# Decoder attention: softmax normalisation straight from PSUM, value products alternating between two bank pairs, next batch's layer norm and transpose moved earlier

A Trainium2 kernel in raw Bass, reviewed for correctness before it was run.

## The reference

~~~python
import numpy as np
import jax
import jax.numpy as jnp
def _softmax(x, axis=-1):
    return jax.nn.softmax(x, axis=axis)
def _gelu(x):
    return jax.nn.gelu(x, approximate=True)
def _silu(x):
    return jax.nn.silu(x)
def _sigmoid(x):
    return jax.nn.sigmoid(x)
def _layernorm(x, axis=-1, eps=1e-05):
    m = jnp.mean(x, axis=axis, keepdims=True)
    v = jnp.var(x, axis=axis, keepdims=True)
    return (x - m) / jnp.sqrt(v + eps)
def _scatter_add(tgt, idx, src, axis=0):
    return tgt.at[idx].add(src)
def _segment_sum(src, seg, n):
    return jax.ops.segment_sum(src, seg, n)
kernel_name = 'mk_decoder_preln_d1_seqx_r4_133749'
def setup_inputs(seed: int=0):
    np.random.seed(seed)
    _w = jnp.asarray
    def _rec_inputs():
        import jax
        import jax.numpy as jnp
        _rk = jax.random.key(seed)
        x = 0.0003765 + 1 * jax.random.normal(jax.random.fold_in(_rk, 1), (8, 256, 512), jnp.float32)
        _lenS = 256 - jax.random.randint(jax.random.fold_in(_rk, 7), (8,), 0, max(1, 256 // 4) + 1, jnp.int32)
        _lenS2 = 256 - jax.random.randint(jax.random.fold_in(_rk, 8), (8,), 0, max(1, 256 // 4) + 1, jnp.int32)
        _ctx_2048P = jax.random.normal(jax.random.fold_in(_rk, 11), (8, 16, 512), jnp.float32)
        _ctx_2048c = jax.random.dirichlet(jax.random.fold_in(_rk, 511), 0.3 * jnp.ones((16,), jnp.float32), (8, 256))
        _ctx_2048t = jnp.einsum('bsk,bkd->bsd', _ctx_2048c, _ctx_2048P)
        _ctx_2048t = _ctx_2048t * jax.lax.rsqrt(jnp.mean(jnp.square(_ctx_2048t)) + 1e-12) * 0.953939
        ctx_2048 = -0.000292821 + 1.00034 * (_ctx_2048t + 0.3 * jax.random.normal(jax.random.fold_in(_rk, 611), (8, 256, 512), jnp.float32))
        return (x, ctx_2048)
    x, ctx_2048 = _rec_inputs()
    def _L0_attn_setup():
        import jax, jax.numpy as jnp
        import numpy as np
        import math
        N_HEADS = 32
        N_GROUPS = 8
        D_HEAD = 64
        D_MODEL = 512
        def _rope(x):
            S, D = (x.shape[-2], x.shape[-1])
            inv_freq = 1.0 / 10000.0 ** (jnp.arange(0, D, 2, dtype=jnp.float32) / D)
            freqs = jnp.arange(S, dtype=jnp.float32)[:, None] * inv_freq[None, :]
            cos = jnp.repeat(jnp.cos(freqs), 2, axis=-1)
            sin = jnp.repeat(jnp.sin(freqs), 2, axis=-1)
            x2 = x.reshape(*x.shape[:-1], D // 2, 2)
            rot = jnp.stack([-x2[..., 1], x2[..., 0]], axis=-1).reshape(x.shape)
            return x * cos + rot * sin
        key = jax.random.key(seed)
        ks = jax.random.split(key, 6)
        hidden_states = jax.random.normal(ks[0], (2, 512, D_MODEL), dtype=jnp.float32)
        s = 0.02
        Wq = jax.random.normal(ks[1], (D_MODEL, N_HEADS * D_HEAD), dtype=jnp.float32) * s
        Wk = jax.random.normal(ks[2], (D_MODEL, N_GROUPS * D_HEAD), dtype=jnp.float32) * s
        Wv = jax.random.normal(ks[3], (D_MODEL, N_GROUPS * D_HEAD), dtype=jnp.float32) * s
        Wo = jax.random.normal(ks[4], (N_HEADS * D_HEAD, D_MODEL), dtype=jnp.float32) * s
        bo = jnp.zeros((D_MODEL,), dtype=jnp.float32)
        return {'hidden_states': hidden_states, 'Wq': Wq, 'Wk': Wk, 'Wv': Wv, 'Wo': Wo, 'bo': bo}
    _L0_attn_all = _L0_attn_setup()
    _L0_attn_in = {k: v for k, v in _L0_attn_all.items() if k in ('Wq', 'Wk', 'Wv', 'Wo', 'bo')}
    del _L0_attn_all
    def _L0_xattn_setup():
        import jax, jax.numpy as jnp
        import numpy as np
        key = jax.random.key(seed)
        k1, k2, k3, k4, k5 = jax.random.split(key, 5)
        B, D_MODEL, L = (2, 256, 512)
        HEAD_DIM = 8
        H = D_MODEL // HEAD_DIM
        return {'k': jax.random.normal(k1, (B, D_MODEL, L), dtype=jnp.float32), 'v': jax.random.normal(k2, (B, D_MODEL, L), dtype=jnp.float32), 'q': jax.random.normal(k3, (B, D_MODEL, L), dtype=jnp.float32), 'ssm_kernel': jax.random.normal(k4, (H, L), dtype=jnp.float32), 'D': jax.random.normal(k5, (H,), dtype=jnp.float32), 'head_dim': HEAD_DIM}
    _L0_xattn_all = _L0_xattn_setup()
    _L0_xattn_in = {k: v for k, v in _L0_xattn_all.items() if k in ('ssm_kernel', 'D')}
    del _L0_xattn_all
    def _L0_ffn_setup():
        import jax, jax.numpy as jnp
        import numpy as np
        GROUP_SIZE = 64
        def ternary_quant(w_fp32, g=GROUP_SIZE):
            w = w_fp32.astype(jnp.bfloat16)
            w_g = w.reshape(-1, g)
            scale = jnp.clip(jnp.mean(jnp.abs(w_g), axis=-1, keepdims=True), 1e-08, None)
            q = jnp.clip(jnp.round(w_g / scale), -1, 1)
            w_hat = (q * scale).reshape(w.shape)
            return w + jax.lax.stop_gradient(w_hat - w)
        def rms_norm(x):
            eps = jnp.finfo(x.dtype).eps.astype(jnp.float32)
            xf = x.astype(jnp.float32)
            inv = jax.lax.rsqrt(jnp.mean(xf * xf, axis=-1, keepdims=True) + eps)
            return (xf * inv).astype(x.dtype)
        key = jax.random.key(seed)
        k1, k2, k3 = jax.random.split(key, 3)
        B, S, D = (2, 512, 512)
        H = 4 * D
        x = jax.random.normal(k1, (B, S, D), dtype=jnp.float32).astype(jnp.bfloat16)
        w_gate_up = jax.random.normal(k2, (2 * H, D), dtype=jnp.float32) * 0.02
        w_proj = jax.random.normal(k3, (D, H), dtype=jnp.float32) * 0.02
        return {'x': x, 'w_gate_up': w_gate_up, 'w_proj': w_proj}
    _L0_ffn_all = _L0_ffn_setup()
    _L0_ffn_in = {k: v for k, v in _L0_ffn_all.items() if k in ('w_gate_up', 'w_proj')}
    del _L0_ffn_all
    return {'x': x, 'ctx_2048': ctx_2048, 'L0_attn_Wq': _L0_attn_in['Wq'], 'L0_attn_Wk': _L0_attn_in['Wk'], 'L0_attn_Wv': _L0_attn_in['Wv'], 'L0_attn_Wo': _L0_attn_in['Wo'], 'L0_attn_bo': _L0_attn_in['bo'], 'L0_xattn_ssm_kernel': _L0_xattn_in['ssm_kernel'], 'L0_xattn_D': _L0_xattn_in['D'], 'L0_ffn_w_gate_up': _L0_ffn_in['w_gate_up'], 'L0_ffn_w_proj': _L0_ffn_in['w_proj']}
def reference(x, ctx_2048, L0_attn_Wq, L0_attn_Wk, L0_attn_Wv, L0_attn_Wo, L0_attn_bo, L0_xattn_ssm_kernel, L0_xattn_D, L0_ffn_w_gate_up, L0_ffn_w_proj):
    import jax
    import jax.numpy as jnp
    def _L0_attn_ref(hidden_states, Wq, Wk, Wv, Wo, bo):
        import jax, jax.numpy as jnp
        import numpy as np
        import math
        N_HEADS = 32
        N_GROUPS = 8
        D_HEAD = 64
        D_MODEL = 512
        def _rope(x):
            S, D = (x.shape[-2], x.shape[-1])
            inv_freq = 1.0 / 10000.0 ** (jnp.arange(0, D, 2, dtype=jnp.float32) / D)
            freqs = jnp.arange(S, dtype=jnp.float32)[:, None] * inv_freq[None, :]
            cos = jnp.repeat(jnp.cos(freqs), 2, axis=-1)
            sin = jnp.repeat(jnp.sin(freqs), 2, axis=-1)
            x2 = x.reshape(*x.shape[:-1], D // 2, 2)
            rot = jnp.stack([-x2[..., 1], x2[..., 0]], axis=-1).reshape(x.shape)
            return x * cos + rot * sin
        N, S, _ = hidden_states.shape
        n_rep = N_HEADS // N_GROUPS
        q = (hidden_states @ Wq).reshape(N, S, N_HEADS, D_HEAD).transpose(0, 2, 1, 3)
        k = (hidden_states @ Wk).reshape(N, S, N_GROUPS, D_HEAD).transpose(0, 2, 1, 3)
        v = (hidden_states @ Wv).reshape(N, S, N_GROUPS, D_HEAD).transpose(0, 2, 1, 3)
        q = _rope(q)
        k = _rope(k)
        k = jnp.repeat(k, n_rep, axis=1)
        v = jnp.repeat(v, n_rep, axis=1)
        scores = jnp.einsum('bhsd,bhtd->bhst', q, k)
        slopes = 2.0 ** (-(jnp.arange(1, N_HEADS + 1, dtype=jnp.float32) * 8.0 / N_HEADS))
        pos = jnp.arange(S, dtype=jnp.float32)
        alibi = -jnp.abs(pos[:, None] - pos[None, :])[None] * slopes[:, None, None]
        scores = (scores + alibi[None]) / math.sqrt(D_HEAD)
        scores = 30.0 * jnp.tanh(scores / 30.0)
        causal = jnp.tril(jnp.ones((S, S), dtype=bool))
        scores = jnp.where(causal[None, None], scores, -jnp.inf)
        probs = jax.nn.softmax(scores, axis=-1)
        ctx = jnp.einsum('bhst,bhtd->bhsd', probs, v)
        ctx = ctx.transpose(0, 2, 1, 3).reshape(N, S, N_HEADS * D_HEAD)
        return ctx @ Wo + bo
    def _L0_xattn_ref(k, v, q, ssm_kernel, D, head_dim):
        import jax, jax.numpy as jnp
        import numpy as np
        B, HD, L = k.shape
        H = HD // head_dim
        fft_size = 2 * L
        k_ = k.reshape(B, H, head_dim, L)
        v_ = v.reshape(B, H, head_dim, L)
        q_ = q.reshape(B, H, head_dim, L)
        kv = jnp.einsum('bhil,bhjl->bijhl', k_, v_)
        kv_f = jnp.fft.rfft(kv, n=fft_size)
        kernel_f = jnp.fft.rfft(ssm_kernel, n=fft_size)
        y = jnp.fft.irfft(kv_f * kernel_f, n=fft_size)[..., :L]
        out = y + kv * D[None, None, None, :, None]
        out = jnp.einsum('bijhl,bhil->bjhl', out, q_)
        out = jnp.transpose(out, (0, 2, 1, 3)).reshape(B, H * head_dim, L)
        return out.astype(k.dtype)
    def _L0_ffn_ref(x, w_gate_up, w_proj):
        import jax, jax.numpy as jnp
        import numpy as np
        GROUP_SIZE = 64
        def ternary_quant(w_fp32, g=GROUP_SIZE):
            w = w_fp32.astype(jnp.bfloat16)
            w_g = w.reshape(-1, g)
            scale = jnp.clip(jnp.mean(jnp.abs(w_g), axis=-1, keepdims=True), 1e-08, None)
            q = jnp.clip(jnp.round(w_g / scale), -1, 1)
            w_hat = (q * scale).reshape(w.shape)
            return w + jax.lax.stop_gradient(w_hat - w)
        def rms_norm(x):
            eps = jnp.finfo(x.dtype).eps.astype(jnp.float32)
            xf = x.astype(jnp.float32)
            inv = jax.lax.rsqrt(jnp.mean(xf * xf, axis=-1, keepdims=True) + eps)
            return (xf * inv).astype(x.dtype)
        wq_gu = ternary_quant(w_gate_up)
        gu = jnp.einsum('bsd,hd->bsh', x, wq_gu)
        gate, up = jnp.split(gu, 2, axis=-1)
        h = jax.nn.silu(gate) * up
        hn = rms_norm(h)
        wq_p = ternary_quant(w_proj)
        return jnp.einsum('bsh,dh->bsd', hn, wq_p)
    x = x + _L0_attn_ref(_layernorm(x, axis=-1), L0_attn_Wq, L0_attn_Wk, L0_attn_Wv, L0_attn_Wo, L0_attn_bo)
    x = x + _L0_xattn_ref(ctx_2048, ctx_2048, _layernorm(x, axis=-1), L0_xattn_ssm_kernel, L0_xattn_D, 8)
    x = x + _L0_ffn_ref(_layernorm(x, axis=-1), L0_ffn_w_gate_up, L0_ffn_w_proj)
    return x
_drawn_inputs = setup_inputs
def setup_inputs(seed=0):
    import zlib
    import numpy as np
    out = dict(_drawn_inputs(seed))
    spreads = {'L0_attn_bo': (0.0, 0.1)}
    factors = {'L0_attn_Wq': 4.55, 'L0_attn_Wk': 4.544, 'L0_ffn_w_gate_up': 5.229, 'L0_ffn_w_proj': 5.222}
    for name, (base, spread) in spreads.items():
        noise = np.random.default_rng([zlib.crc32(name.encode()), seed]).standard_normal(out[name].shape)
        drawn = base * np.exp(spread * noise) if base else spread * noise
        out[name] = jnp.asarray(drawn.astype(out[name].dtype))
    for name, factor in factors.items():
        out[name] = (out[name] * factor).astype(out[name].dtype)
    return out
~~~

## The kernel before

This version passed the check below.

Parts that the change does not touch are left out, as marked.

~~~python
from contextlib import ExitStack
import concourse.bass as bass
import numpy as np
from concourse import mybir
F32 = mybir.dt.float32
F16 = mybir.dt.float16
BF16 = mybir.dt.bfloat16
I32 = mybir.dt.int32
ALU = mybir.AluOpType
ACT = mybir.ActivationFunctionType
AX_X = mybir.AxisListType.X
AX_XY = mybir.AxisListType.XY
ABSMAX = bass.bass_isa.ReduceOp.absmax
P = 128
B, S, D = 8, 256, 512
TT = S // P
DB = D // P
NH, NG, DH = 32, 8, 64
REP = NH // NG
QT, KT = NH // 2, NG // 2
KV = NG * DH
CB = NH * DH // P
CAUSAL = S + P
HM, HD = 32, 8
ND = HD // 2 + 1
WRAP = HD + ND - 1
LB = D // P
HID = 4 * D
HB = HID // P
GROUP = 64
AHEAD = 4
WQT = (2 * HID * D + D * HID) // (P * 512) // B
GUT = 2 * HID // P // B
LN_EPS = 1e-5
RMS_EPS = float(np.finfo(np.float32).eps)
ACT_SCALE = 2.0 ** 8
W_TOP = 2.0 ** 13
V_DOWN = 2.0 ** -17
SQ = 32
Q_PIECES, O_PIECES = 4, 8
CAP = 30.0
SLOPES = [float(np.float32(2.0) ** np.float32(-(h + 1) * 8.0 / NH)) for h in range(NH)]
def decoder_layer(nc, x, ctx_pairs, wq, wk, wv, wo, bo, kern, dcoef, w_gu, w_p, rope_cos, rope_sin, dist, ident, head_rows, out):
    x2_d = nc.dram_tensor("x2_scratch", (B * S, D), F32).ap()
    kpad_d = nc.dram_tensor("kernel_padded", (HM, P + D), F32).ap()
    guq_d = nc.dram_tensor("gate_up_ternary", (2 * HID, D), BF16).ap()
    pq_d = nc.dram_tensor("proj_ternary", (D, HID), BF16).ap()
# ... lines 48 to 54 left out
    with ExitStack() as stack:
        def sem(name):
            return stack.enter_context(nc.semaphore(name))
        def sb_in(where):
            return lambda name, shape, dt=F32: where.enter_context(nc.sbuf_tensor(name, shape, dt))
        sb = sb_in(stack)
        bank = stack.enter_context(nc.psum_tensor("bank", [P, 8, 512], F32))
# ... lines 62 to 151 left out
        I_K, I_V, I_Q, I_O = range(4)
# ... lines 153 to 155 left out
        W_PIECES = {
# ... lines 157 to 161 left out
        FIRST = {I_K: 0, I_V: 1, I_Q: 2, I_O: 2 + Q_PIECES}
# ... lines 163 to 188 left out
        hT_hi_done = sem("hT_hi_done")
        hT_lo_done = sem("hT_lo_done")
        k_filled = sem("k_filled")
        v_filled = sem("v_filled")
# ... lines 193 to 195 left out
        k_ready = sem("k_ready")
        v_ready = sem("v_ready")
        q_parts = sem("q_parts")
        q_ready = sem("q_ready")
        sc_filled = sem("sc_filled")
        biased = sem("biased")
        tanh_done = sem("tanh_done")
        exp_done = sem("exp_done")
        masked = sem("masked")
        pv_filled = sem("pv_filled")
        sums_copied = sem("sums_copied")
        rsum_turned = sem("rsum_turned")
        ctx_done = sem("ctx_done")
        rsum_inverted = sem("rsum_inverted")
        rsum_done = sem("rsum_done")
        ctx_hi_done = sem("ctx_hi_done")
        ctx_lo_done = sem("ctx_lo_done")
        pv_free = sem("pv_free")
        wo_filled = sem("wo_filled")
        wo_undone = sem("wo_undone")
        x2_ready = sem("x2_ready")
        x2_stored = sem("x2_stored")
        w_rounded = sem("w_rounded")
        gsum_done = sem("gsum_done")
        gstep = sem("gstep")
# ... lines 221 to 251 left out
        rms_turned = sem("rms_turned")
        mean_done = sem("mean_done")
        rms_done = sem("rms_done")
        hn_done = sem("hn_done")
        hn_hi_done = sem("hn_hi_done")
        hn_lo_done = sem("hn_lo_done")
        down_filled = sem("down_filled")
        y_done = sem("y_done")
        out_stored = sem("out_stored")
        N_ROPE, N_CONST = 3, 2
        QUANT_STORES = 16 * (1 + WQT - GUT)
        STEPS = NG + 2
        PREP_AT, TURN_AT = 3, 5
        ROUND_AT, GROUPS_AT = 5, 6
        WO_SCALED = O_PIECES // 2
        LATE = 2
        TURN = 512
        GU_TURNS = 2 * HID // TURN
        TURNS = GU_TURNS + HID // TURN
        passed = sem("passed")
        def wait_apart(eng, signal, value):
            eng.wait_ge(signal, value)
            eng.sem_inc(passed, 1)
        block = stack.enter_context(nc.Block())
        @block.sync
        def _(sp):
            def load_x(b):
                sp.dma_start(xin[:], x_t[b]).then_inc(xin_in, 16)
            def load_residual(b):
                sp.dma_start(xres[:], x_t[b]).then_inc(xres_in, 16)
            def load_ffn(b):
                sp.dma_start(wffn[:, 0:GUT, :], gu_t[b]).then_inc(wffn_in, 16)
# ... lines 284 to 290 left out
            def store_x2(b):
                sp.wait_ge(x2_ready, TT * (b + 1))
                sp.dma_start(x2_t[b], xres[:]).then_inc(x2_stored, 16)
            def load_piece(n, dst, src):
                sp.dma_start(dst, src).then_inc(w_in[n], 16)
            sp.dma_start(ident_s[:], ident).then_inc(ident_in, 16)
            load_x(0)
# ... lines 298 to 359 left out
        def _(pe):
            def split_product(dst, pairs, first, last):
                n = len(pairs)
                for k, ((lh, ll), (rh, rl)) in enumerate(pairs):
                    pe.matmul(dst, lh, rh, start=first and k == 0, stop=False)
                    pe.matmul(dst, lh, rl, start=False, stop=False)
                    mm = pe.matmul(dst, ll, rh, start=False, stop=last and k == n - 1)
                return mm
            def turn(b, i):
                pe.wait_ge(ln_done, TT * b + i + 1)
                for k in range(DB):
                    mm = pe.transpose(bank[:, i, k * P:(k + 1) * P], xin[:, i, k * P:(k + 1) * P], ident_s[:])
                mm.then_inc(t_filled, 1)
            def feature_tile(dst, col):
                return split_product(dst, [((w_hi[:, k, col:col + P], w_lo[:, k, col:col + P]), (hT_hi[:, k, :], hT_lo[:, k, :]))
                                           for k in range(DB)], True, True)
            def project_keys(b):
                pe.wait_ge(hT_lo_done, TT * (b + 1))
                for u in range(2):
                    for t in range(2):
                        mm = feature_tile(bank[:, u, t * S:(t + 1) * S], NH * DH + (2 * u + t) * P)
                    mm.then_inc(k_filled, 1)
            def project_queries(b, units):
                for u in units:
                    if u < 2:
                        pe.wait_ge(k_parts, 2 * b + u + 1)
                    else:
                        pe.wait_ge(q_parts, NG * b + u - 1)
                    for t in range(2):
                        mm = feature_tile(bank[:, u % 2, t * S:(t + 1) * S], (2 * u + t) * P)
                    mm.then_inc(q_filled, 1)
            def project_values(b, at=0):
                for i in range(TT):
                    if at == 0:
                        pe.wait_ge(q_parts, NG * (b + 1) - 1 + i)
                    mm = split_product(bank[:, at + i, :],
                                       [((hT_hi[:, k, i * P:(i + 1) * P], hT_lo[:, k, i * P:(i + 1) * P]),
                                         (w_hi[:, k, NH * DH + KV:], w_lo[:, k, NH * DH + KV:])) for k in range(DB)],
                                       True, True)
                    mm.then_inc(v_filled, 1)
            def scores(b, g):
                if g == 0:
                    pe.wait_ge(k_ready, 2 * (b + 1))
                if g % 2 == 0:
                    pe.wait_ge(q_ready, NG * b + g + 2)
                if g:
                    pe.wait_ge(biased, NG * b + g)
                for h in range(REP):
                    q = qT1[:, REP * (g // 2) + h, :]
                    pe.matmul(bank[:, 2 + h, 0:S], kz[:, g // 2, g % 2, 0:P], q, start=True, stop=True)
                    mm = pe.matmul(bank[:, 2 + h, S:CAUSAL], kz[:, g // 2, g % 2, P:S], q[:, P:S], start=True, stop=True)
                    mm.then_inc(sc_filled, 1)
            def values(b, g):
                pe.wait_ge(masked, NG * b + g + 1)
                pe.wait_ge(v_ready, TT * (b + 1))
                pe.wait_ge(pv_free, (NG + 1) * b + g + 1)
                n = g % 3
                for o in range(2):
                    dst = bank[:, 6 + o, :].rearrange("p (h s) -> p h s", h=2)
                    pe.matmul(dst, v1[:, 0, g, :], sc[:, n, o:REP:2, 0:S], start=True, stop=False)
                    mm = pe.matmul(dst[:, :, P:S], v1[:, 1, g, :], sc[:, n, o:REP:2, S:CAUSAL], start=False, stop=True)
                    mm.then_inc(pv_filled, 1)
            def output(b, i):
                if i == 0:
                    pe.wait_ge(ctx_lo_done, NG * (b + 1))
                    pe.wait_ge(pv_free, (NG + 1) * b + NG + 1)
                cols = slice(i * P, (i + 1) * P)
                mm = split_product(bank[:, 6 + i, :],
                                   [((ctx_hi[:, c, cols], ctx_lo[:, c, cols]), (wo_hi[:, c, :], wo_lo[:, c, :]))
                                    for c in range(CB)], True, True)
                mm.then_inc(wo_filled, 1)
            def attend(b, first=False, last=False):
                for step in range(STEPS):
                    if step < NG:
                        scores(b, step)
                    if step < TT and not first:
                        output(b - 1, step)
                    if step == NG and not last:
                        project_keys(b + 1)
                    if step == NG + 1 and not last:
                        project_queries(b + 1, range(0, 2))
                    if step >= 2:
                        values(b, step - 2)
                    if step == TURN_AT and not last:
                        for i in range(TT):
                            turn(b + 1, i)
                if not last:
                    project_queries(b + 1, range(2, NG))
                    project_values(b + 1)
            pe.wait_ge(ident_in, 16)
            for i in range(TT):
                turn(0, i)
            pe.wait_ge(w_lo_done, FIRST[I_K] + 1)
            project_keys(0)
            pe.wait_ge(w_lo_done, FIRST[I_V] + 1)
# ... lines 455 to 464 left out
            for i in range(TT):
                output(B - 1, i)
            def convolve(h, n):
                p = n % 2
                pe.wait_ge(kv_ready, h + 1)
                for l in range(LB):
                    dst = bank[:, 4 * p + l, :].rearrange("p (b c) -> p b c", c=HD * HD)[:, :, 0:ND * HD]
                    for m in range(l + 1):
                        d = l - m
                        mm = pe.matmul(dst, toep[:, n, d * P:(d + 1) * P], kv[:, p, m * B:(m + 1) * B, :],
                                       start=(m == 0), stop=(m == l))
                mm.then_inc(y_filled, 1)
# ... lines 477 to 559 left out
        def _(act):
# ... lines 561 to 564 left out
            def project(b, at=0):
                for i in range(TT):
                    act.wait_ge(v_filled, TT * b + i + 1)
                    act.activation(v1[:, i, :, 0:DH], bank[:, at + i, :].rearrange("p (g c) -> p g c", g=NG),
                                   ACT.Copy, scale=V_DOWN).then_inc(v_ready, 1)
            def high_weight(n, c):
                raw, hi, _ = W_PIECES[n][c]
                act.wait_ge(wscale_step, 4 * (n + 1))
                if n == I_O:
                    act.wait_ge(wo_in[c % 2], 16 * (O_PIECES // 2 + c // 2 + 1))
                    act.activation(raw, raw, ACT.Copy, scale=wscale[:, n:n + 1]).then_inc(wo_scaled, 1)
                    act.wait_ge(wo_scaled, c + 1)
                    act.copy(hi, raw).then_inc(w_hi_done, 1)
                else:
                    act.activation(hi, raw, ACT.Copy, scale=wscale[:, n:n + 1]).then_inc(w_hi_done, 1)
            def take_values(b, g, first):
                for o in range(2):
                    act.wait_ge(pv_filled, 2 * (NG * b + g) + o + 1)
                    if o == 0 and (g or not first):
                        act.wait_ge(rsum_turned, NG * b + g)
                    last = act.copy(rsum[o * DH:(o + 1) * DH], bank[DH:P, 6 + o, :])
                last.then_inc(sums_copied, 1)
                if g >= 2:
                    act.wait_ge(ctx_lo_done, NG * b + g - 1)
                elif not first:
                    act.wait_ge(x2_ready, TT * b)
                for o in range(2):
                    last = act.copy(ctx32[o * DH:(o + 1) * DH, g % 2].rearrange("p h s -> p (h s)"), bank[0:DH, 6 + o, :])
                last.then_inc(pv_free, 1)
            def high_ctx(b, g):
                act.wait_ge(ctx_done, NG * b + g + 1)
                act.activation(ctx_hi[:, 2 * g:2 * g + 2, :], ctx32[:, g % 2], ACT.Copy).then_inc(ctx_hi_done, 1)
            def sign(b, t):
                act.wait_ge(split_done, WQT * b + t + 1)
                act.activation(wffn_q[:, t, :], wffn_q[:, t, :], ACT.Sign).then_inc(sign_done, 1)
            def attend(b, first=False, last=False):
                for step in range(STEPS):
                    if step < NG:
                        s = sc[:, step % 3].rearrange("p h c -> p (h c)")
                        act.wait_ge(biased, NG * b + step + 1)
                        act.activation(s, s, ACT.Tanh, scale=1.0 / (DH ** 0.5 * CAP)).then_inc(tanh_done, 1)
                        act.wait_ge(tanh_done, NG * b + step + 1)
                        act.activation(s, s, ACT.Exp, scale=CAP).then_inc(exp_done, 1)
                    if first and WO_SCALED < step <= WO_SCALED + O_PIECES // 2:
                        for c in range(2):
                            high_weight(I_O, 2 * (step - WO_SCALED - 1) + c)
                    if step >= 3:
                        high_ctx(b, step - 3)
                    if step >= 2:
                        take_values(b, step - 2, first)
                    if step == TURN_AT and not last:
                        for i in range(TT):
                            high(b + 1, i)
                    if step == ROUND_AT:
                        act.wait_ge(wffn_in, 32 * (b + 1))
                        act.copy(w_bf[:], wffn[:]).then_inc(w_rounded, 1)
                    if step > GROUPS_AT:
                        sign(b, step - GROUPS_AT - 1)
                high_ctx(b, NG - 1)
                for t in range(STEPS - GROUPS_AT - 1, WQT):
                    sign(b, t)
                if not last:
# ... lines 627 to 640 left out
            with act.Fori(0, B) as b:
                for i in range(TT):
                    act.wait_ge(t2_filled, TT * b + i + 1)
                    src = bank[:, 6 + i, :].rearrange("p (l h r) -> p l h r", l=LB, r=HD)
                    dst = qT[:, :, bass.ds(b, 1), i * (HM // TT):(i + 1) * (HM // TT), :].rearrange("p l a h r -> p l (a h) r")
                    act.copy(dst[:, :, :, 0:HD], src)
                    act.copy(dst[:, :, :, HD:WRAP], src[:, :, :, 0:WRAP - HD]).then_inc(qT_free, 1)
            act.wait_ge(quant_stored, QUANT_STORES * B)
            for n in range(TURNS):
# ... lines 650 to 652 left out
                if n < GU_TURNS:
                    rows = slice(n * TURN, (n + 1) * TURN)
                    act.dma_start_transpose(guT[:, :, rows], guq_d[rows]).then_inc(tern_in, 16)
                else:
                    cols = slice((n - GU_TURNS) * TURN, (n - GU_TURNS + 1) * TURN)
# ... lines 658 to 672 left out
            def high_hidden(b, p, q):
                act.wait_ge(hn_done, 4 * b + q + 1)
                act.copy(hn_hi[:, 4 * q:4 * q + 4, :], hid[:, p, 4 * q:4 * q + 4, :]).then_inc(hn_hi_done, 1)
            def ffn(b, p, first=False, last=False):
                if not last:
# ... lines 678 to 702 left out
        def _(dve):
            def statistics(src, i, n):
                dve.bn_stats(ln_stats[:, i, :], src).then_inc(ln_step, 1)
                wait_apart(dve, ln_step, 2 * n + 1)
                dve.bn_aggr(ln_mv[:, i, :], ln_stats[:, i, :]).then_inc(ln_step, 1)
            def standardise(dst, src, i, n, done):
                dve.wait_ge(rstd_done, n + 1)
                dve.tensor_scalar(dst, src, ln_mv[:, i, 0:1], ln_rstd[:, i:i + 1], ALU.subtract, ALU.mult).then_inc(done, 1)
            def prepare(b):
                dve.wait_ge(xin_in, 16 * (b + 1))
                for i in range(TT):
                    statistics(xin[:, i, :], i, TT * b + i)
            def prepared(b):
                for i in range(TT):
                    standardise(xin[:, i, :], xin[:, i, :], i, b, ln_done)
            def low(b, i):
                dve.wait_ge(hT_hi_done, TT * b + i + 1)
                dve.scalar_tensor_tensor(hT_lo[:, :, i * P:(i + 1) * P], bank[:, i, :].rearrange("p (k s) -> p k s", k=DB),
                                         ACT_SCALE, hT_hi[:, :, i * P:(i + 1) * P], ALU.mult, ALU.subtract
                                         ).then_inc(hT_lo_done, 1)
            def rotate(n, u, cos, sin, parts_done):
                src = bank[:, u, :].rearrange("p (t s) -> p t s", t=2)
                def table(t, rows):
                    return t[rows].unsqueeze(1).to_broadcast([rows.stop - rows.start, 2, S])
                dve.tensor_tensor(parts[:, n, 0], src, table(cos, slice(0, P)), ALU.mult)
                lower, upper = slice(0, DH), slice(DH, P)
                dve.tensor_tensor(parts[lower, n, 1], src[upper], table(sin, upper), ALU.mult)
                dve.tensor_tensor(parts[upper, n, 1], src[lower], table(sin, lower), ALU.mult).then_inc(parts_done, 1)
            def rotate_keys(b, first=False):
                if not first:
# ... lines 733 to 736 left out
            def sum_keys(b):
# ... lines 738 to 740 left out
                for u in range(2):
                    dve.wait_ge(k_summed, 2 * b + u + 1)
                    for v in range(2):
                        last = dve.tensor_scalar(kz[:, 2 * u:2 * u + 2, v, :], parts[:, u, 0], undo_qk[:, v:v + 1], None, ALU.mult)
                    last.then_inc(k_ready, 1)
            def rotate_queries(b, units):
                for u in units:
                    dve.wait_ge(q_filled, NG * b + u + 1)
                    if u < 2:
                        dve.wait_ge(k_ready, 2 * b + u + 1)
                    else:
                        dve.wait_ge(q_ready, NG * b + u - 1)
                    rotate(u % 2, u % 2, cos_s, sin_s, q_parts)
            def bias(b, g):
                for h in range(REP):
                    dve.wait_ge(sc_filled, REP * (NG * b + g) + h + 1)
                    last = dve.scalar_tensor_tensor(sc[:, g % 3, h, :], dist_s[:], SLOPES[REP * g + h],
                                                    bank[:, 2 + h, 0:CAUSAL], ALU.mult, ALU.add)
                last.then_inc(biased, 1)
            def normalise(b, g):
                n = NG * b + g + 1
                dve.wait_ge(sums_copied, n)
                dve.transpose(rsumT[:], rsum[:]).then_inc(rsum_turned, 1)
                dve.wait_ge(rsum_turned, n)
                dve.reciprocal(rinv[:], rsumT[:].rearrange("p (n c) -> p n c", c=SQ)[:, :, 0]).then_inc(rsum_inverted, 1)
                dve.wait_ge(rsum_inverted, n)
                dve.transpose(rsumT[:], rinv[:].unsqueeze(2).to_broadcast([P, 2 * S // SQ, SQ])).then_inc(rsum_done, 1)
                dve.wait_ge(rsum_done, n)
                dve.wait_ge(pv_free, (NG + 1) * b + g + 2)
                c = ctx32[:, g % 2].rearrange("p h s -> p (h s)")
                dve.tensor_tensor(c, c, rsumT[:], ALU.mult).then_inc(ctx_done, 1)
            def output(b, i, dst=None):
                if i == 0:
                    dve.wait_ge(xres_in, 16 * (b + 1))
                dve.wait_ge(wo_filled, TT * b + i + 1)
                scratch = ctx32[:].rearrange("p a h s -> p (a h s)")[:, i * D:(i + 1) * D]
                dve.scalar_tensor_tensor(scratch, bank[:, 6 + i, :], undo_o[:], bo_s[:], ALU.mult, ALU.add).then_inc(wo_undone, 1)
                dve.wait_ge(wo_undone, TT * b + i + 1)
                dve.tensor_tensor(xres[:, i, :] if dst is None else dst, xres[:, i, :], scratch, ALU.add).then_inc(x2_ready, 1)
                if i == TT - 1:
                    dve.sem_inc(pv_free, 1)
            def largest_of_piece(n, c):
                if n == I_O:
                    dve.wait_ge(wo_in[c % 2], 16 * (c // 2 + 1))
                else:
                    dve.wait_ge(w_in[FIRST[n] + c], 16)
                raw = W_PIECES[n][c][0]
                if len(W_PIECES[n]) == 1:
                    dve.tensor_reduce(wmax[:, n:n + 1], raw, AX_XY, ALU.max, apply_absolute_value=True).then_inc(wmax_done, 1)
                else:
                    dve.tensor_reduce(wmax_piece[:, FIRST[n] - 2 + c:FIRST[n] - 1 + c], raw, AX_XY, ALU.max,
                                      apply_absolute_value=True).then_inc(wpiece_done, 1)
# ... lines 793 to 796 left out
            def find_scale(n):
                dve.wait_ge(wtop_done, n + 1)
                one = slice(n, n + 1)
                dve.tensor_scalar(wpow[:, one].bitcast(I32), wtop[:, one].bitcast(I32), 0x7F800000, None,
                                  ALU.bitwise_and).then_inc(wscale_step, 1)
# ... lines 802 to 805 left out
                dve.wait_ge(wscale_step, 4 * n + 3)
                dve.tensor_scalar(wscale[:, one], winv[:, one], W_TOP, None, ALU.mult).then_inc(wscale_step, 1)
            def low_weight(n, c):
                raw, hi, lo = W_PIECES[n][c]
                dve.wait_ge(w_hi_done, FIRST[n] + c + 1)
                dve.scalar_tensor_tensor(lo, raw, wscale[:, n:n + 1], hi, ALU.mult, ALU.subtract).then_inc(w_lo_done, 1)
            def weigh_wo(step):
                if step < WO_SCALED:
                    for c in range(2):
                        largest_of_piece(I_O, 2 * step + c)
                if step == WO_SCALED - 1:
                    largest_of_pieces(I_O)
                if step == WO_SCALED:
                    find_scale(I_O)
                    dve.tensor_scalar(undo_o[:], wpow[:, I_V:I_V + 1], wpow[:, I_O:I_O + 1],
                                      1.0 / (ACT_SCALE * W_TOP * W_TOP * V_DOWN), ALU.mult, ALU.mult).then_inc(undo_done, 1)
            def attend(b, first=False, last=False):
                for step in range(STEPS):
                    if step < NG:
                        bias(b, step)
                    if step < TT and not first:
                        output(b - 1, step)
                    if step == PREP_AT and not last:
                        prepare(b + 1)
                    if step == PREP_AT + 1 and not last:
                        prepared(b + 1)
                    if step == NG and not last:
                        rotate_keys(b + 1)
                        sum_keys(b + 1)
                    if step == NG + 1 and not last:
                        rotate_queries(b + 1, range(0, 2))
                    if step >= 2:
                        normalise(b, step - 2)
                    if first:
                        weigh_wo(step)
                    if step == GROUPS_AT:
                        dve.wait_ge(w_rounded, b + 1)
                        dve.tensor_reduce(gsum[:], w_bf[:].rearrange("p t (n c) -> p t n c", c=GROUP), AX_X, ALU.add,
                                          apply_absolute_value=True).then_inc(gsum_done, 1)
                    if step == TURN_AT and not last:
                        for i in range(TT):
                            low(b + 1, i)
                if not last:
                    rotate_queries(b + 1, range(2, NG))
            def undo_scale(dst, src, n):
                dve.tensor_scalar(dst[:], src[:], wpow[:, n:n + 1], 1.0 / (ACT_SCALE * W_TOP), ALU.mult, ALU.mult).then_inc(undo_done, 1)
            prepare(0)
            largest_of_piece(I_K, 0)
            prepared(0)
            largest_of_piece(I_V, 0)
            find_scale(I_K)
            low_weight(I_K, 0)
            for i in range(TT):
                low(0, i)
            find_scale(I_V)
            low_weight(I_V, 0)
# ... lines 862 to 881 left out
            dve.wait_ge(w_lo_done, FIRST[I_Q])
            dve.sem_inc(pv_free, 1)
            attend(0, first=True)
            with dve.Fori(1, B - 1) as b:
# ... lines 886 to 897 left out
            for i in range(TT):
                dve.wait_ge(x2_ready, TT * (B - 1) + i + 1)
                statistics2((B - 1) * TT + i)
            for n in range(B * TT):
# ... lines 902 to 907 left out
                dve.tensor_scalar(hbuf[:, n % 2, :], x2r[:, n, :], ln2_mv[:, n, 0:1], ln2_rstd[:, n:n + 1],
                                  ALU.subtract, ALU.mult).then_inc(h2_done, 1)
            dve.wait_ge(qT_free, TT * B)
            dve.sem_inc(mix_done, 1)
# ... lines 912 to 945 left out
            def gated(b, p, n):
                dve.wait_ge(silu_done, HB // 2 * b + n + 1)
                dve.scalar_tensor_tensor(hid[:, p, 2 * n:2 * n + 2, :].rearrange("p a s -> p (a s)"), bank[:, 2 + n % 2, :],
                                         1.0 / ACT_SCALE, silu[:, n % 2], ALU.mult, ALU.mult).then_inc(hid_done, 1)
            def mean_square(b):
                dve.wait_ge(sum_filled, b + 1)
                dve.transpose(sumT[:], bank[:, 4, 0:S]).then_inc(sum_turned, 1)
                wait_apart(dve, sum_turned, b + 1)
                dve.tensor_scalar(mean[:], sumT[:].rearrange("p (n c) -> p n c", c=SQ)[:, :, 0], 1.0 / (HID * ACT_SCALE ** 2),
                                  RMS_EPS / ACT_SCALE ** 2, ALU.mult, ALU.add).then_inc(mean_done, 1)
            def spread_rms(b):
                wait_apart(dve, rms_done, b + 1)
                dve.transpose(rmsT[:], rms[:].unsqueeze(2).to_broadcast([P, S // SQ, SQ])).then_inc(rms_turned, 1)
            def scaled(b, p, q):
# ... lines 960 to 962 left out
                h = hid[:, p, 4 * q:4 * q + 4, :]
                dve.tensor_tensor(h, h, rmsT[:].unsqueeze(1).to_broadcast([P, 4, S]), ALU.mult).then_inc(hn_done, 1)
            def low_hidden(b, p, q):
                dve.wait_ge(hn_hi_done, 4 * b + q + 1)
                rows = slice(4 * q, 4 * q + 4)
                dve.tensor_tensor(hn_lo[:, rows, :], hid[:, p, rows, :], hn_hi[:, rows, :], ALU.subtract).then_inc(hn_lo_done, 1)
            def finish(b):
                for i in range(TT):
                    tok = x2r[:, bass.ds(TT * b + i, 1), :].rearrange("p a d -> p (a d)")
                    dve.wait_ge(down_filled, TT * b + i + 1)
                    dve.scalar_tensor_tensor(tok, bank[:, 4 + i, :], 1.0 / ACT_SCALE, tok, ALU.mult, ALU.add).then_inc(y_done, 1)
            def ffn(b, p, first=False, last=False):
                for n in range(HB // 2):
# ... lines 976 to 1011 left out
        def _(pool):
            NS = 512 // GROUP
            def deviation(n, steps=None, mv=ln_mv, var=ln_var, rstd=ln_rstd, tiles=slice(0, TT)):
                wait_apart(pool, ln_step, 2 * TT * (n + 1) if steps is None else steps)
                v, r = var[:, tiles], rstd[:, tiles]
                pool.tensor_scalar(v, mv[:, tiles, 1], LN_EPS, None, ALU.add).then_inc(var_done, 1)
# ... lines 1018 to 1032 left out
            def low_ctx(b, g):
                pool.wait_ge(ctx_hi_done, NG * b + g + 1)
                pool.tensor_tensor(ctx_lo[:, 2 * g:2 * g + 2, :], ctx32[:, g % 2], ctx_hi[:, 2 * g:2 * g + 2, :],
                                   ALU.subtract).then_inc(ctx_lo_done, 1)
            def group_scales(b):
                wait_apart(pool, gsum_done, b + 1)
                pool.tensor_scalar(gscale[:], gsum[:], 1.0 / GROUP, 1e-8, ALU.mult, ALU.max).then_inc(gstep, 1)
                wait_apart(pool, gstep, 2 * b + 1)
                pool.tensor_scalar(ghalf[:], gscale[:], 0.5, None, ALU.mult)
                pool.tensor_scalar(gthr[:], gscale[:], 257.0 / 512.0, None, ALU.mult).then_inc(gstep, 1)
                pool.wait_ge(gstep, 2 * b + 2)
            def groups(a):
                return a.rearrange("p (n c) -> p n c", c=GROUP)
            def spread(a, t):
                return a[:, t, :].unsqueeze(2).to_broadcast([P, NS, GROUP])
            def thresholds(b, t):
                w = groups(w_bf[:, t, :])
                pool.tensor_tensor(groups(wffn_q[:, t, 0:512]), w, spread(gthr, t), ALU.add)
                pool.tensor_tensor(groups(wffn_q[:, t, 512:1024]), w, spread(gthr, t), ALU.subtract).then_inc(split_done, 1)
            def ternary(b, t, parts=range(4)):
                base = 3 * (WQT * b + t)
                w, below, above = w_bf[:, t, :], wffn_q[:, t, 0:512], wffn_q[:, t, 512:1024]
                for part in parts:
# ... lines 1056 to 1060 left out
                    if part == 1:
                        pool.tensor_tensor(groups(above), groups(above), spread(ghalf, t), ALU.mult).then_inc(quant_step, 1)
                    if part == 2:
                        pool.tensor_tensor(below, above, w, ALU.subtract).then_inc(quant_step, 1)
                    if part == 3:
                        pool.tensor_tensor(below, w, below, ALU.add).then_inc(quant_done, 1)
            def largest(n):
                pool.wait_ge(wmax_done, n + 1)
                pool.partition_all_reduce(wtop[:, n:n + 1], wmax[:, n:n + 1], P, ABSMAX).then_inc(wtop_done, 1)
            def late_ternary(b, step):
                for t in range(LATE + 2 * step, LATE + 2 * step + 2):
                    ternary(b, t)
            def attend(b, first=False, last=False):
                for step in range(STEPS):
                    if step < NG:
                        mask(b, step)
                    if step < 2 and not first:
                        late_ternary(b - 1, step)
                    if step == WO_SCALED - 1 and first:
                        largest(I_O)
                    if step == PREP_AT and not last:
                        deviation(b + 1)
                    if first and WO_SCALED < step <= WO_SCALED + O_PIECES // 2:
                        for c in range(2 * (step - WO_SCALED - 1), 2 * (step - WO_SCALED)):
                            raw, hi, lo = W_PIECES[I_O][c]
                            pool.wait_ge(w_hi_done, FIRST[I_O] + c + 1)
                            pool.tensor_tensor(lo, raw, hi, ALU.subtract).then_inc(wo_lo_done, 1)
                    if step == NG + 1 and not last:
                        add_parts(b + 1, range(0, 2))
                    if step >= 3:
                        low_ctx(b, step - 3)
                    if step == GROUPS_AT:
                        group_scales(b)
                    if step >= GROUPS_AT:
                        thresholds(b, step - GROUPS_AT)
                low_ctx(b, NG - 1)
                for n in range(NG - 2):
                    if not last:
                        add_parts(b + 1, range(n + 2, n + 3))
                    if n < 2:
                        thresholds(b, STEPS - GROUPS_AT + n)
                    else:
                        ternary(b, (n - 2) // 2, (range(0, 2), range(2, 4))[n % 2])
            pool.memset(exponent[:], -0.5).then_inc(fills, 1)
            pool.memset(v1[:, :, :, DH:P], 1.0).then_inc(fills, 1)
            pool.wait_ge(fills, 1)
            deviation(0)
            for n in (I_K, I_V, I_Q):
                largest(n)
# ... lines 1110 to 1115 left out
            def products(n):
# ... lines 1117 to 1119 left out
                here = c[:, :, 0:HD].unsqueeze(2).to_broadcast([P, LB * B, ND, HD])
                pool.tensor_tensor(kv[:, p].rearrange("p c (n r) -> p c n r", r=HD), here, ahead, ALU.mult).then_inc(kv_ready, 1)
            early, rest = slice(0, (B - 1) * TT), slice((B - 1) * TT, B * TT)
            deviation(B, 2 * (B * TT + early.stop), ln2_mv, ln2_var, ln2_rstd, early)
# ... lines 1124 to 1164 left out
def shape_constants():
    inv_freq = (1.0 / np.float32(10000.0) ** (np.arange(0, DH, 2, dtype=np.float32) / np.float32(DH))).astype(np.float32)
    freqs = inv_freq[:, None] * np.arange(S, dtype=np.float32)[None, :]
    cos = np.tile(np.cos(freqs).astype(np.float32), (4, 1))
    sin = np.tile(np.sin(freqs).astype(np.float32), (4, 1))
# ... lines 1170 to 1175 left out
def kernel(x, ctx_2048, L0_attn_Wq, L0_attn_Wk, L0_attn_Wv, L0_attn_Wo, L0_attn_bo, L0_xattn_ssm_kernel, L0_xattn_D,
# ... lines 1177 to 1192 left out
    aps = [nc.dram_tensor(n, a.shape, mybir.dt.from_np(a.dtype), kind="ExternalInput").ap() for n, a in arrays.items()]
    out = nc.dram_tensor("out", (B, S, D), F32, kind="ExternalOutput").ap()
# ... lines 1195 to 1198 left out
~~~

## The change

The attention loop should stop stalling on one PSUM pair for the value products. Groups 1, 3 and 5 now use banks 0 and 1, and the other groups keep banks 6 and 7. VectorE multiplies the PSUM result by the inverted sums directly into `ctx32`, so ScalarE only copies the sums and `ctx_done` disappears. To free banks 0 and 1 in time, the next batch's statistics, transposes and splits move to steps 0 to 2.

~~~diff
--- before.py
+++ after.py
@@ -204,9 +204,8 @@
         masked = sem("masked")
         pv_filled = sem("pv_filled")
         sums_copied = sem("sums_copied")
         rsum_turned = sem("rsum_turned")
-        ctx_done = sem("ctx_done")
         rsum_inverted = sem("rsum_inverted")
         rsum_done = sem("rsum_done")
         ctx_hi_done = sem("ctx_hi_done")
         ctx_lo_done = sem("ctx_lo_done")
@@ -260,15 +259,17 @@
         out_stored = sem("out_stored")
         N_ROPE, N_CONST = 3, 2
         QUANT_STORES = 16 * (1 + WQT - GUT)
         STEPS = NG + 2
-        PREP_AT, TURN_AT = 3, 5
+        PREP_AT, TURN_AT = 0, 1
         ROUND_AT, GROUPS_AT = 5, 6
         WO_SCALED = O_PIECES // 2
         LATE = 2
         TURN = 512
         GU_TURNS = 2 * HID // TURN
         TURNS = GU_TURNS + HID // TURN
+        def pv_bank(g):
+            return 0 if g in (1, 3, 5) else 6
         passed = sem("passed")
         def wait_apart(eng, signal, value):
             eng.wait_ge(signal, value)
             eng.sem_inc(passed, 1)
@@ -374,8 +375,10 @@
                 return split_product(dst, [((w_hi[:, k, col:col + P], w_lo[:, k, col:col + P]), (hT_hi[:, k, :], hT_lo[:, k, :]))
                                            for k in range(DB)], True, True)
             def project_keys(b):
                 pe.wait_ge(hT_lo_done, TT * (b + 1))
+                if not isinstance(b, int) or b:
+                    pe.wait_ge(pv_free, (NG + 1) * (b - 1) + 5 + 2)
                 for u in range(2):
                     for t in range(2):
                         mm = feature_tile(bank[:, u, t * S:(t + 1) * S], NH * DH + (2 * u + t) * P)
                     mm.then_inc(k_filled, 1)
@@ -408,15 +411,21 @@
                     q = qT1[:, REP * (g // 2) + h, :]
                     pe.matmul(bank[:, 2 + h, 0:S], kz[:, g // 2, g % 2, 0:P], q, start=True, stop=True)
                     mm = pe.matmul(bank[:, 2 + h, S:CAUSAL], kz[:, g // 2, g % 2, P:S], q[:, P:S], start=True, stop=True)
                     mm.then_inc(sc_filled, 1)
-            def values(b, g):
+            def values(b, g, last):
                 pe.wait_ge(masked, NG * b + g + 1)
                 pe.wait_ge(v_ready, TT * (b + 1))
-                pe.wait_ge(pv_free, (NG + 1) * b + g + 1)
+                if g == 0:
+                    pe.wait_ge(pv_free, (NG + 1) * b + 1)
+                elif g == 1:
+                    pe.wait_ge(hT_lo_done, TT * (b + 1 if last else b + 2))
+                else:
+                    before = g - 1 if g == NG - 1 else g - 2
+                    pe.wait_ge(pv_free, (NG + 1) * b + before + 2)
                 n = g % 3
                 for o in range(2):
-                    dst = bank[:, 6 + o, :].rearrange("p (h s) -> p h s", h=2)
+                    dst = bank[:, pv_bank(g) + o, :].rearrange("p (h s) -> p h s", h=2)
                     pe.matmul(dst, v1[:, 0, g, :], sc[:, n, o:REP:2, 0:S], start=True, stop=False)
                     mm = pe.matmul(dst[:, :, P:S], v1[:, 1, g, :], sc[:, n, o:REP:2, S:CAUSAL], start=False, stop=True)
                     mm.then_inc(pv_filled, 1)
             def output(b, i):
@@ -438,9 +447,9 @@
                         project_keys(b + 1)
                     if step == NG + 1 and not last:
                         project_queries(b + 1, range(0, 2))
                     if step >= 2:
-                        values(b, step - 2)
+                        values(b, step - 2, last)
                     if step == TURN_AT and not last:
                         for i in range(TT):
                             turn(b + 1, i)
                 if not last:
@@ -576,24 +585,17 @@
                     act.wait_ge(wo_scaled, c + 1)
                     act.copy(hi, raw).then_inc(w_hi_done, 1)
                 else:
                     act.activation(hi, raw, ACT.Copy, scale=wscale[:, n:n + 1]).then_inc(w_hi_done, 1)
-            def take_values(b, g, first):
+            def take_sums(b, g, first):
                 for o in range(2):
                     act.wait_ge(pv_filled, 2 * (NG * b + g) + o + 1)
                     if o == 0 and (g or not first):
                         act.wait_ge(rsum_turned, NG * b + g)
-                    last = act.copy(rsum[o * DH:(o + 1) * DH], bank[DH:P, 6 + o, :])
+                    last = act.copy(rsum[o * DH:(o + 1) * DH], bank[DH:P, pv_bank(g) + o, :])
                 last.then_inc(sums_copied, 1)
-                if g >= 2:
-                    act.wait_ge(ctx_lo_done, NG * b + g - 1)
-                elif not first:
-                    act.wait_ge(x2_ready, TT * b)
-                for o in range(2):
-                    last = act.copy(ctx32[o * DH:(o + 1) * DH, g % 2].rearrange("p h s -> p (h s)"), bank[0:DH, 6 + o, :])
-                last.then_inc(pv_free, 1)
             def high_ctx(b, g):
-                act.wait_ge(ctx_done, NG * b + g + 1)
+                act.wait_ge(pv_free, (NG + 1) * b + g + 2)
                 act.activation(ctx_hi[:, 2 * g:2 * g + 2, :], ctx32[:, g % 2], ACT.Copy).then_inc(ctx_hi_done, 1)
             def sign(b, t):
                 act.wait_ge(split_done, WQT * b + t + 1)
                 act.activation(wffn_q[:, t, :], wffn_q[:, t, :], ACT.Sign).then_inc(sign_done, 1)
@@ -607,12 +609,12 @@
                         act.activation(s, s, ACT.Exp, scale=CAP).then_inc(exp_done, 1)
                     if first and WO_SCALED < step <= WO_SCALED + O_PIECES // 2:
                         for c in range(2):
                             high_weight(I_O, 2 * (step - WO_SCALED - 1) + c)
+                    if step >= 2:
+                        take_sums(b, step - 2, first)
                     if step >= 3:
                         high_ctx(b, step - 3)
-                    if step >= 2:
-                        take_values(b, step - 2, first)
                     if step == TURN_AT and not last:
                         for i in range(TT):
                             high(b + 1, i)
                     if step == ROUND_AT:
@@ -756,20 +758,26 @@
                     dve.wait_ge(sc_filled, REP * (NG * b + g) + h + 1)
                     last = dve.scalar_tensor_tensor(sc[:, g % 3, h, :], dist_s[:], SLOPES[REP * g + h],
                                                     bank[:, 2 + h, 0:CAUSAL], ALU.mult, ALU.add)
                 last.then_inc(biased, 1)
-            def normalise(b, g):
+            def normalise(b, g, first):
                 n = NG * b + g + 1
                 dve.wait_ge(sums_copied, n)
                 dve.transpose(rsumT[:], rsum[:]).then_inc(rsum_turned, 1)
                 dve.wait_ge(rsum_turned, n)
                 dve.reciprocal(rinv[:], rsumT[:].rearrange("p (n c) -> p n c", c=SQ)[:, :, 0]).then_inc(rsum_inverted, 1)
                 dve.wait_ge(rsum_inverted, n)
                 dve.transpose(rsumT[:], rinv[:].unsqueeze(2).to_broadcast([P, 2 * S // SQ, SQ])).then_inc(rsum_done, 1)
                 dve.wait_ge(rsum_done, n)
-                dve.wait_ge(pv_free, (NG + 1) * b + g + 2)
-                c = ctx32[:, g % 2].rearrange("p h s -> p (h s)")
-                dve.tensor_tensor(c, c, rsumT[:], ALU.mult).then_inc(ctx_done, 1)
+                if g >= 2:
+                    dve.wait_ge(ctx_lo_done, NG * b + g - 1)
+                elif g == 0 and not first:
+                    dve.wait_ge(x2_ready, TT * b)
+                for o in range(2):
+                    rows = slice(o * DH, (o + 1) * DH)
+                    last = dve.tensor_tensor(ctx32[rows, g % 2].rearrange("p h s -> p (h s)"), bank[0:DH, pv_bank(g) + o, :],
+                                             rsumT[rows], ALU.mult)
+                last.then_inc(pv_free, 1)
             def output(b, i, dst=None):
                 if i == 0:
                     dve.wait_ge(xres_in, 16 * (b + 1))
                 dve.wait_ge(wo_filled, TT * b + i + 1)
@@ -822,30 +830,30 @@
             def attend(b, first=False, last=False):
                 for step in range(STEPS):
                     if step < NG:
                         bias(b, step)
-                    if step < TT and not first:
-                        output(b - 1, step)
                     if step == PREP_AT and not last:
                         prepare(b + 1)
                     if step == PREP_AT + 1 and not last:
                         prepared(b + 1)
+                    if step == TURN_AT + 1 and not last:
+                        for i in range(TT):
+                            low(b + 1, i)
+                    if step < TT and not first:
+                        output(b - 1, step)
                     if step == NG and not last:
                         rotate_keys(b + 1)
                         sum_keys(b + 1)
                     if step == NG + 1 and not last:
                         rotate_queries(b + 1, range(0, 2))
                     if step >= 2:
-                        normalise(b, step - 2)
+                        normalise(b, step - 2, first)
                     if first:
                         weigh_wo(step)
                     if step == GROUPS_AT:
                         dve.wait_ge(w_rounded, b + 1)
                         dve.tensor_reduce(gsum[:], w_bf[:].rearrange("p t (n c) -> p t n c", c=GROUP), AX_X, ALU.add,
                                           apply_absolute_value=True).then_inc(gsum_done, 1)
-                    if step == TURN_AT and not last:
-                        for i in range(TT):
-                            low(b + 1, i)
                 if not last:
                     rotate_queries(b + 1, range(2, NG))
             def undo_scale(dst, src, n):
                 dve.tensor_scalar(dst[:], src[:], wpow[:, n:n + 1], 1.0 / (ACT_SCALE * W_TOP), ALU.mult, ALU.mult).then_inc(undo_done, 1)
@@ -1073,14 +1081,14 @@
             def attend(b, first=False, last=False):
                 for step in range(STEPS):
                     if step < NG:
                         mask(b, step)
+                    if step == PREP_AT and not last:
+                        deviation(b + 1)
                     if step < 2 and not first:
                         late_ternary(b - 1, step)
                     if step == WO_SCALED - 1 and first:
                         largest(I_O)
-                    if step == PREP_AT and not last:
-                        deviation(b + 1)
                     if first and WO_SCALED < step <= WO_SCALED + O_PIECES // 2:
                         for c in range(2 * (step - WO_SCALED - 1), 2 * (step - WO_SCALED)):
                             raw, hi, lo = W_PIECES[I_O][c]
                             pool.wait_ge(w_hi_done, FIRST[I_O] + c + 1)
~~~

## The check

The check is the build for the chip, then a run in the instruction-level simulator with its race detector on. The run must end, and the outputs must be finite and agree with the reference within bounds. The ways it can end:

A. it passes
B. a data race: two accesses to the same memory (SBUF, PSUM or DRAM) that nothing orders, a PSUM bank conflict among them
C. a semaphore race: a wait that different increments can meet, or an increment or clear that is not ordered with a wait and can change what the wait sees
D. deadlock or hang: instructions wait on each other for ever, whether the build finds the cycle, the simulator stops, or the run times out
E. NaN or inf turns up in an output or on the way
F. wrong values: finite, but they differ from the reference by more than the check allows
G. a read of memory that was never written or still holds another tile's data, or an access out of bounds
H. the build refuses the kernel: no space, an operand or instruction that the hardware rules do not allow, or a check of the builder such as low-precision accumulation
I. the chip stops the program with an error

## The review, before the run

**Banks 0 and 1.**
- `turn(b+1)` now runs at step 1, before `values` has waited on `v_ready`. ACT may still be reading `project(b)` there.
- An ordering chain does exist: ACT `project(b)`, then `exp_done` of step 0, pool `mask(b, 0)`, `deviation(b+1)`, `rstd_done`, `ln_done`, PE. This assumes that the unseen `mask` waits on `exp_done`.
- `values(b, 1)` waits `hT_lo_done` for TT*(b+2). That covers ACT `high` and DVE `low`. In the last batch `v_ready` covers it.
- Groups 3 and 5 wait for groups 1 and 3. `project_keys(b+1)` waits (NG+1)*b+7, which is group 5. Safe.

**Banks 6 and 7.** Groups 0, 2, 4, 6 and 7 use them. The waits are on output(b-1), then on groups 0, 2, 4 and 6, with `before = g - 1` only for g=7. Safe.

**`pv_free` counts.** It starts at 1, gains eight per batch from `normalise` and one from `output`. Group g therefore ends at 9b+g+2, as `high_ctx` and PE expect. All increments now come from DVE.

**`ctx32`.** `normalise(g)` waits `ctx_lo_done` of g-2. The g=0 wait on `x2_ready` covers the scratch reads for both halves. Safe.

**`rsum`.** ACT waits `rsum_turned` before overwriting. Safe.

**`rsumT`, the least trusted place.**
- The two closing multiplies of `normalise(g)` read `rsumT[rows]` and finish at `pv_free`. `normalise(g+1)` then overwrites it with `dve.transpose(rsumT[:], rsum[:])` after waiting only on `sums_copied`.
- Formerly ACT ran `high_ctx(g)`, which waited on `ctx_done`, before copying the sums of g+1. So `sums_copied` implied that the multiply had finished. `take_sums` now precedes `high_ctx`, and that implication is gone.
- For g+1 up to 5, ACT first waits on `biased` of step g+3. DVE issued that bias after `normalise(g)`, so order is recovered.
- For 5 to 6 in a middle batch, `project_keys(b+1)` waits on group 5 before PE reaches `values(6)`. Order is recovered again.
- For 6 to 7, `values(7)` waits on group 6.
- In the last batch there is no bias at step 8 and no `project_keys`. `values(6)` waits only on group 4, and ACT has passed only `high_ctx(4)`. No chain leads from the multiplies of group 5 to `sums_copied` of group 6. The transpose is an unordered write after a read on DVE.
- The VectorE page of the Trainium skill says the drain between operations is no data fence. Its measured case is a read after a write, so this write after a read may be harmless on silicon.
- The kernel nevertheless guards the same shape elsewhere. `rotate_queries` waits on DVE's own `k_ready` before rewriting `parts`. The new code waits on DVE's own `x2_ready` before rewriting `ctx32`. That suggests the detector wants such ordering.

**Deadlock.**
- DVE now waits for `xin_in` of b+1 at step 0, before `output(b-1)` and, in the first batch, before `weigh_wo(0)`.
- If SP issues `load_x(b+1)` behind `store_x2(b-1)`, behind the late ternary stores, or behind the first Wo pass, the engines lock. That order is in unseen lines. Issuing the load as soon as `t_filled` allows would be natural.
- The visible steps 0 to 9 were traced across PE, ACT, DVE and pool, and no cycle was found.

**Operands.** For o=1 the multiply takes PSUM partitions 0-63 and SBUF partitions 64-127. Only one input is in SBUF, so the start-quadrant rule for two SBUF inputs does not apply.

**Numerics and uninitialised reads.** The product is the same as before, without an intermediate copy. Each whole bank is started by a `start=True` matmul. Safe.

**Other buffers.** `hT_hi` and `hT_lo` are rewritten only after `t_filled`, which follows PE's last reads. `sc` is reused after `sums_copied` of g-3. `convolve` follows `output(B-1)`, which waits for every group.

Chances: A 36, B 43, C 2, D 14, E 1, F 1, G 1, H 2, I 0.
Forecast: B

## The result

The version failed with a data race.

~~~text
RaceCondition: Single-core race (core 0)
WRITE(rsumT) without proper synchronization with prior op READ(rsumT) which is DVE instruction #996, but this WRITE is only synchronized with DVE instructions through #995.
Prior Instruction I-6195 : DVE TensorTensor wait:S[ctx_lo_done]>=60 out=[dt.float32@ctx32_set+512:[[1024, 64], [1, 512]]] in=[dt.float32@bank_set:[[4096, 64], [1, 512]], dt.float32@rsumT_set:[[512, 64], [1, 512]]] op=AluOpType.mult 
Current Instruction I-6198 : DVE StreamTranspose wait:S[sums_copied]>=63 out=[dt.float32@rsumT_set:[[512, 128], [1, 512]]] in=[dt.float32@rsum_set:[[512, 128], [1, 512]]]  update:S[rsum_turned]++1
~~~

## The repair

A later version passed the same check. Against the failing version:

~~~diff
--- before.py
+++ after.py
@@ -755,18 +755,19 @@
                     rotate(u % 2, u % 2, cos_s, sin_s, q_parts)
             def bias(b, g):
                 for h in range(REP):
                     dve.wait_ge(sc_filled, REP * (NG * b + g) + h + 1)
                     last = dve.scalar_tensor_tensor(sc[:, g % 3, h, :], dist_s[:], SLOPES[REP * g + h],
                                                     bank[:, 2 + h, 0:CAUSAL], ALU.mult, ALU.add)
                 last.then_inc(biased, 1)
             def normalise(b, g, first):
                 n = NG * b + g + 1
+                dve.wait_ge(pv_free, (NG + 1) * b + g + 1)
                 dve.wait_ge(sums_copied, n)
                 dve.transpose(rsumT[:], rsum[:]).then_inc(rsum_turned, 1)
                 dve.wait_ge(rsum_turned, n)
                 dve.reciprocal(rinv[:], rsumT[:].rearrange("p (n c) -> p n c", c=SQ)[:, :, 0]).then_inc(rsum_inverted, 1)
                 dve.wait_ge(rsum_inverted, n)
                 dve.transpose(rsumT[:], rinv[:].unsqueeze(2).to_broadcast([P, 2 * S // SQ, SQ])).then_inc(rsum_done, 1)
                 dve.wait_ge(rsum_done, n)
                 if g >= 2:
                     dve.wait_ge(ctx_lo_done, NG * b + g - 1)
~~~

## Why

**The fault.** `normalise(g)` ends with two multiplies that read `rsumT[rows]`. `normalise(g+1)` begins by overwriting that buffer, and its only wait is on `sums_copied`:

`dve.wait_ge(sums_copied, n)`
`dve.transpose(rsumT[:], rsum[:]).then_inc(rsum_turned, 1)`

Before the change, ACT called `high_ctx(b, step - 3)` ahead of `take_values(b, step - 2, first)`. `high_ctx` waited on `ctx_done`, which the multiply incremented. So the next `sums_copied` carried the news that the multiply had finished. The change put `take_sums` ahead of `high_ctx` and made `high_ctx` wait on `pv_free` instead. By the time ACT waits for the multiply of group g, it has already announced the sums of group g+1.

**Which trip.** The transpose waits for `sums_copied` 63. With n = 8b+g+1, that is b=7, g=6. The earlier multiply waits for `ctx_lo_done` 60. With 8b+g-1, that is b=7, g=5. Its operands agree:
- `ctx32_set+512` is the half for an odd group.
- `bank_set` at offset 0 is `pv_bank(5)`, which is 0.
- 64 partitions of `rsumT` from partition 0 are the o=0 half.

The message says DVE is synchronised only through #995, one instruction before the multiply. By its place, that is the transpose whose `rsum_done` DVE had waited for.

**Why only there.** Other waits order the remaining pairs by chance.
- For 0→1 to 4→5, ACT waits for `biased` of step g+3 before it takes the sums of group g+1. DVE issues that bias after `normalise(g)`.
- For 5→6 with another batch to come, `project_keys(b+1)` makes PE wait for group 5 on `pv_free`, ahead of `values(6)`.
- For 6→7, `values(7)` has `before = g - 1`, so PE waits for group 6.
- For 7→0 of the next batch, the bias of step 2 orders the two.

In the last batch, step 8 has neither a bias nor `project_keys`. `values(6)` waits for `(NG + 1) * b + before + 2` with before=4, which is 63+6 = 69. That is group 4. `masked` for group 6 leads back to the bias of step 6, which is older than the multiplies of group 5. Nothing links group 5's multiplies to `sums_copied` 63.

**The repair.** It is one line: `dve.wait_ge(pv_free, (NG + 1) * b + g + 1)`. For b=7, g=6 the value is 70. Group 5's increment brings `pv_free` to 63+5+2 = 70. That increment sits on the o=1 multiply, which DVE issues after the o=0 multiply named in the message, and the detector accepts it for both.

This is a real ordering edge, not a silenced check: the writer waits for the reader's own completion, whatever PE and ACT do. For g=0 the value is 9b+1, which the start-up `sem_inc` or `output(b-1)` supplies earlier in DVE's program. DVE waits only on its own earlier increments, so the line cannot deadlock.

The two bank pairs, the earlier layer norm and turn, and the direct multiply from PSUM are unchanged in the repaired version, which passes. They were not at fault in themselves.

**Not settled.** Restoring the order of `high_ctx` and `take_sums` on ACT, now that `high_ctx` waits on `pv_free`, would also give the edge, not run. Whether the values would have come out wrong is not shown, since the run stopped at the race.

## On a chip

Probably only the checker objects on trn2. By the model of held instructions on the Trainium skill's page "VectorE: DVE Perf Modes", a Vector instruction whose SBUF output starts in another quadrant than the last one waits until every earlier Vector instruction has finished; here the o=1 multiply writes from partition 64 and the transpose from partition 0. That page calls this a model which no vendor document describes, its measured stale data are reads after writes only, and no chip run is shown.

## The review in hindsight

The review named the buffer, the two groups, the batch and the letter. The deciding step was to ask what `sums_copied` had implied before the change: "`take_sums` now precedes `high_ctx`, and that implication is gone." It then went through the pairs of groups within a batch until "In the last batch there is no bias at step 8 and no `project_keys`."

Testing only a middle batch would have closed the suspicion wrongly. It also found in `rotate_queries` that the kernel already guards a DVE write after a DVE read with DVE's own semaphore, which made it likely that the detector wants such a wait.

One weak spot concerns the chip, not the forecast. "this write after a read may be harmless on silicon" rested only on the measured case being of the other kind. The start quadrants of the o=1 multiply and the transpose, both visible in the code, gave a firmer ground through the rule for held instructions.

## What to carry to other kernels

When a change reorders two calls on one engine or retires a semaphore, list what each later signal used to imply about other engines, and check every buffer that relied on it. Two instructions on the same engine can still need an edge for a write after a read: the detector refused a VectorE pair without one here. Walk the last trip separately, because code under `not last` may be carrying an ordering by accident. A direct wait on the reader's own completion does not depend on such chains.
